# A change to a kernel

A Trainium2 kernel in raw Bass. Each change is traced through the code before it is run; then its result is given, and at the end why.

## The inputs

From the reference program:

~~~python
kernel_name = 'mk_conv_seq_d4_conv_nchw96_r2_73770f'
~~~

The reference program's inputs, by name, type and shape:

~~~text
x: float32 [8, 48, 64, 64]
L0_conv_r_m: float32 []
L0_conv_wh_m: float32 [48, 5]
L0_conv_ww_m: float32 [48, 5]
L0_conv_r_l: float32 []
L0_conv_wh_l: float32 [48, 5]
L0_conv_ww_l: float32 [48, 5]
L0_conv_w_fuse: float32 [48, 48]
L0_conv_bnf_g: float32 [48]
L0_conv_bnf_b: float32 [48]
L0_conv_bnf_m: float32 [48]
L0_conv_bnf_v: float32 [48]
L0_conv_dg_wh: float32 [48, 3]
L0_conv_dg_ww: float32 [48, 3]
L0_conv_dg_g: float32 [48]
L0_conv_dg_b: float32 [48]
L0_conv_dg_m: float32 [48]
L0_conv_dg_v: float32 [48]
L0_conv_act_a: float32 [48]
L0_conv_ca_w1: float32 [8, 48]
L0_conv_ca_g: float32 [8]
L0_conv_ca_b: float32 [8]
L0_conv_ca_m: float32 [8]
L0_conv_ca_v: float32 [8]
L0_conv_ca_a: float32 [8]
L0_conv_ca_wh: float32 [48, 8]
L0_conv_ca_ww: float32 [48, 8]
L1_conv_w_f: float32 [192, 96, 3, 3]
L1_conv_b_f: float32 [192]
L1_conv_w_b: float32 [192, 96, 3, 3]
L1_conv_b_b: float32 [192]
L1_conv_w_proj: float32 [48, 96]
L1_conv_gamma: float32 [48]
L1_conv_beta: float32 [48]
L2_conv_w_f: float32 [192, 96, 3, 3]
L2_conv_b_f: float32 [192]
L2_conv_w_b: float32 [192, 96, 3, 3]
L2_conv_b_b: float32 [192]
L2_conv_w_proj: float32 [48, 96]
L2_conv_gamma: float32 [48]
L2_conv_beta: float32 [48]
L3_conv_w1: float32 [288, 48]
L3_conv_g1: float32 [288]
L3_conv_b1: float32 [288]
L3_conv_m1: float32 [288]
L3_conv_v1: float32 [288]
L3_conv_wd: float32 [288, 1, 3, 3]
L3_conv_gd: float32 [288]
L3_conv_bd: float32 [288]
L3_conv_md: float32 [288]
L3_conv_vd: float32 [288]
L3_conv_w2: float32 [48, 288]
L3_conv_g2: float32 [48]
L3_conv_b2: float32 [48]
L3_conv_m2: float32 [48]
L3_conv_v2: float32 [48]
~~~

## The kernel

This version passes the check below. Parts that the changes do not touch are left out, as marked.

~~~python
import concourse.bass as bass
from concourse import mybir
from contextlib import ExitStack
import numpy as np
F32 = mybir.dt.float32
F32R = mybir.dt.float32r
I32 = mybir.dt.int32
ALU = mybir.AluOpType
ACT = mybir.ActivationFunctionType
AX = mybir.AxisListType
B, C, H, W = 8, 48, 64, 64
P = 128
HALF = 64
HB = B // 2
PAIRS = C // 2
BW = B * W
WP = W + 2
# ... lines 18 to 37 left out
def held(eng, value):
    return value if isinstance(value, int) else eng.snap(value)
# ... lines 40 to 43 left out
def axial_filters(nc, D, hs):
    ctx = ExitStack()
    NS = 4
    with ctx:
        sems = []
        ctx.callback(release, nc, sems)
        def sb(name, shape, dt=F32):
            return ctx.enter_context(nc.sbuf_tensor(name, shape, dt))
        def sem(name):
            sems.append(nc.alloc_semaphore(name))
            return sems[-1]
        TR = 2 * 32
        taps = sb("taps", [TR, COLS])
# ... lines 57 to 66 left out
        xc = sb("xc", [P, NS, 2, HB, H])
        stage = sb("stage", [P, NS, 2, 2, BW // 2])
        ps = [ctx.enter_context(nc.psum_tensor(f"axps{i}", [P, BW], F32)) for i in range(BANKS)]
# ... lines 70 to 76 left out
        x_in = [sem(f"a_x_in{s}") for s in range(NS)]
# ... lines 78 to 86 left out
        with nc.Block() as block:
# ... lines 88 to 91 left out
                def load(pair, s):
                    sp.dma_start(xr[:, s, :], D["x_rows"][pair]).then_inc(x_in[s], 16)
                    sp.dma_start(xc[:, s], D["x_cols"][pair].rearrange("p (a b y) -> p a b y", a=2, b=HB)
                                 ).then_inc(x_in[s], 16)
                def step(k, last=False):
                    for s in range(NS):
                        pair = held(sp, NS * k + s)
                        ahead = held(sp, NS * k + (s + NS))
                        done = held(sp, NS * k + (s + 1))
                        used = held(sp, 2 * NS * k + (2 * s + 2))
                        if not last:
                            sp.wait_ge(filtered, used)
                            load(ahead, s)
                        sp.wait_ge(staged_a, done)
                        sp.wait_ge(staged_d, done)
                        for q, name in enumerate(("mixed", "edged")):
                            sp.dma_start(D[name][pair], stage[:, s, q].rearrange("p i n -> p (i n)")).then_inc(stored[s], 16)
# ... lines 109 to 116 left out
            def _(pool):
                pool.iota(disti[:, :], [[1, SPAN]], base=-(H - 1), channel_multiplier=0).then_inc(iota_done, 1)
                pool.wait_ge(iota_done, 1)
                pool.memset(hs[32:64, H // 2:, :], 0.0).then_inc(zeroed, 1)
            @block.scalar
            def _(act):
                for n in range(0, NG, 2):
                    act.wait_ge(built, n + 1)
                    g = groups[n]
                    nc.scalar.activation(filt[:, :, g[0]:g[0] + len(g)],
                                         ps[n % BANKS][:, 0:COLS * len(g)].rearrange("p (i c) -> p c i", c=COLS),
                                         ACT.Copy).then_inc(kept_a, 1)
                def step(k):
                    for s in range(NS):
                        act.wait_ge(filtered, 2 * NS * k + 2 * s + 1)
                        wait(act, stored[s], 32 * k)
                        nc.scalar.activation(stage[:, s, :, 0, :], ps[2 * s][:, :].rearrange("p (q n) -> p q n", q=2),
                                             ACT.Copy).then_inc(staged_a, 1)
                peeled(act, PAIRS // NS, step)
# ... lines 136 to 171 left out
                def step(k, last=False):
                    for s in range(NS):
                        dve.wait_ge(filtered, 2 * NS * k + 2 * s + 2)
                        wait(dve, stored[s], 32 * k)
                        nc.vector.tensor_copy(stage[:, s, :, 1, :], ps[2 * s + 1][:, :].rearrange("p (q n) -> p q n", q=2)
                                              ).then_inc(staged_d, 1)
                        if not last:
                            copy_pair(NS * k + (s + NS), s)
# ... lines 180 to 186 left out
            def _(pe):
# ... lines 188 to 202 left out
                def step(k):
                    for s in range(NS):
                        wait(pe, x_in[s], 32 * k + 32)
                        wait(pe, pair_copied, NS * k + s + 1)
                        for i in range(2):
# ... lines 208 to 213 left out
                            for b in range(HB // 2):
                                for h in range(2):
                                    out = bank[h * HALF:(h + 1) * HALF, :].rearrange("p (q b n) -> p q b n", q=2, n=P)
                                    mm = nc.tensor.matmul(out[:, :, b, :], xc[:, s, h, i * HB // 2 + b, :],
# ... lines 218 to 221 left out
def mix_and_attend(nc, D, hs, out_rows):
    ctx = ExitStack()
    K = HALF + C
# ... lines 225 to 229 left out
    with ctx:
        sems = []
        ctx.callback(release, nc, sems)
        def sb(name, shape, dt=F32):
            return ctx.enter_context(nc.sbuf_tensor(name, shape, dt))
        def sem(name):
            sems.append(nc.alloc_semaphore(name))
            return sems[-1]
        kept = hs[:, 0:H // 2, :].rearrange("p a n -> p (a n)").rearrange("p (u n) -> p u n", n=UC)
# ... lines 239 to 256 left out
        ps = [ctx.enter_context(nc.psum_tensor(f"mxps{i}", [P, BW], F32)) for i in range(4)]
        ps_mean = ctx.enter_context(nc.psum_tensor("ps_mean", [P, BW], F32))
        ps_gate = ctx.enter_context(nc.psum_tensor("ps_gate", [P, BW], F32))
        z = mixed[:, 0:2, :].rearrange("p a n -> p (a n)").rearrange("p (a n) -> p a n", n=BW)
        gate = mixed[:, 2, 0:BW].rearrange("p (a n) -> p a n", a=2)
# ... lines 262 to 264 left out
        x_in = [sem(f"m_x_in{s}") for s in range(NL)]
# ... lines 266 to 268 left out
        added = sem("m_added")
        negs = sem("m_negs")
        done = sem("m_done")
# ... lines 272 to 288 left out
        with nc.Block() as block:
            @block.sync
            def _(sp):
# ... lines 292 to 294 left out
                def load(u, s):
                    u = held(sp, u)
                    if isinstance(u, int) and u < NL:
                        sp.wait_ge(zero_m, u + 1)
                        sp.wait_ge(zero_e, u + 1)
                    else:
                        sp.wait_ge(added, held(sp, u - (NL - 1)))
                    for q, tile in (("mixed_c", mixed), ("edged_c", edged)):
                        for h in range(2):
                            sp.dma_start(tile[h * HALF:h * HALF + C, s, :].rearrange("p (y n) -> p y n", y=UNIT),
                                         D[q][:, u, :, h, :]).then_inc(x_in[s], 16)
# ... lines 306 to 313 left out
            def _(pool):
# ... lines 315 to 342 left out
            def _(pe):
# ... lines 344 to 350 left out
                def add_columns(u, first=False):
                    pe.wait_ge(done, u + 1)
                    for j in range(UNIT):
                        mm = nc.tensor.matmul(ps_mean[:, ROW:2 * ROW], w1[0:K, :],
                                              kept[0:K, bass.ds(u, 1), j * ROW:(j + 1) * ROW].rearrange("p a n -> p (a n)"),
                                              start=(first and j == 0), stop=True, skip_group_check=True)
                    mm.then_inc(columns, 1)
# ... lines 358 to 371 left out
                for a in range(2):
                    for h in range(2):
                        lo = h * HALF
                        mm = nc.tensor.matmul(ps_gate[lo:lo + HALF, a * ROW:(a + 1) * ROW],
                                              wg[lo:lo + HALF, a, :], z[lo:lo + HALF, 2, a * ROW:(a + 1) * ROW],
                                              start=(a == 0), stop=True, skip_group_check=True)
                mm.then_inc(widened, 1)
            @block.scalar
            def _(act):
                act.wait_ge(consts, 5)
                def step(u, s):
                    t = s % 2
                    wait(act, done, u - 1)
                    for j in range(2):
                        act.wait_ge(multiplied, 2 * u + (j + 1))
                        nc.scalar.activation(scaled[:, t, j * BW:(j + 1) * BW], ps[2 * t + j][:, :], ACT.Identity,
                                             bias=shift[:, 0:1], scale=scale[:, 0:1]).then_inc(affine, 1)
                    act.wait_ge(added, u + 1)
                    nc.scalar.activation(scaled[:, t, :], total[:, t, :], ACT.Relu, scale=-1.0).then_inc(negs, 1)
# ... lines 391 to 394 left out
                nc.scalar.activation(gate, ps_gate[:, :].rearrange("p (a n) -> p a n", a=2), ACT.Sigmoid).then_inc(gated, 1)
            @block.vector
            def _(dve):
# ... lines 398 to 401 left out
                def add_rows(u):
                    dve.wait_ge(done, u + 1)
                    nc.vector.tensor_reduce(x_sums[:, bass.ds(u, 1), :].rearrange("p a n -> p (a n)"),
                                            kept[:, bass.ds(u, 1), :].rearrange("p a (n w) -> p (a n) w", w=W),
                                            AX.X, ALU.add).then_inc(summed, 1)
                def step(u, s, k):
                    t = s % 2
                    dve.wait_ge(affine, 2 * u + 2)
                    dve.wait_ge(x_in[s], 64 * k + 64)
                    nc.vector.scalar_tensor_tensor(total[:, t, :], edged[:, s, :], scale[:, 1:2], scaled[:, t, :],
                                                   ALU.mult, ALU.add).then_inc(added, 1)
                    if not (isinstance(u, int) and u == 0):
                        add_rows(u - 1)
                    dve.wait_ge(negs, u + 1)
                    nc.vector.scalar_tensor_tensor(kept[:, bass.ds(u, 1), :].rearrange("p a n -> p (a n)"), scaled[:, t, :],
                                                   slope[:, 0:1], total[:, t, :], ALU.mult, ALU.add).then_inc(done, 1)
                for u in range(NL):
                    step(u, u, 0)
                with dve.Fori(1, UNITS // NL) as k:
                    for s in range(NL):
                        step(k * NL + s, s, k)
                add_rows(UNITS - 1)
                dve.wait_ge(normed, 1)
                nc.vector.tensor_scalar(z[:, 1, :], z[:, 0, :], 0.0, cs[:, 2:3], ALU.min, ALU.mult).then_inc(zneg, 1)
                dve.wait_ge(zneg, 1)
                nc.vector.tensor_tensor(z[:, 2, :], z[:, 0, :], z[:, 1, :], ALU.add).then_inc(zdone, 1)
                dve.wait_ge(gated, 1)
                def by_column(u):
                    rows = kept[:, bass.ds(u, 1), :].rearrange("p a (y n) -> p (a y) n", y=UNIT)
                    nc.vector.tensor_tensor(rows, rows, gate[:, 1, :].unsqueeze(1).broadcast_to([P, UNIT, ROW]),
                                            ALU.mult).then_inc(times_w, 1)
                def by_row(u):
                    rows = kept[:, bass.ds(u, 1), :].rearrange("p a (n w) -> p (a n) w", w=W)
                    a_h = gate[:, 0, :].rearrange("p (u n) -> p u n", u=UNITS)
                    dve.wait_ge(times_w, u + 1)
                    nc.vector.tensor_tensor(rows, rows, a_h[:, bass.ds(u, 1), :].rearrange("p a n -> p (a n)").unsqueeze(2)
                                            .broadcast_to([P, UNIT * HB, W]), ALU.mult).then_inc(times_h, 1)
                by_column(0)
                with dve.Fori(1, UNITS) as u:
                    by_column(u)
                    by_row(u - 1)
                by_row(UNITS - 1)
def lstm_scans(nc, D, hs, rows_in, weights, tag):
# ... lines 445 to 450 stand in the diff
        sems = []
        ctx.callback(release, nc, sems)
        def sb(name, shape, dt=F32):
            return ctx.enter_context(nc.sbuf_tensor(name + tag, shape, dt))
# ... lines 455 to 642 stand in the diff
                    step(k)
                step(H // 2 - 1, last=True)
def project_and_norm(nc, D, hs, rows_in, rows_out, weights, params, tag):
    ctx = ExitStack()
    K = HALF + C
    HH = H // 2
    UNIT = 4
    with ctx:
        sems = []
        ctx.callback(release, nc, sems)
        def sb(name, shape, dt=F32):
            return ctx.enter_context(nc.sbuf_tensor(name + tag, shape, dt))
        def sem(name):
            sems.append(nc.alloc_semaphore(name + tag))
            return sems[-1]
        w = sb("pw", [K, HALF])
        par = sb("ppar", [P, 2])
        sumdif = sb("sumdif", [P, 2, P])
        stats = sb("stats", [P, HH, 6])
        mv = sb("mv", [P, 2])
        tot = sb("tot", [P, 4])
        tmp = sb("ptmp", [P, 6])
        cs = sb("pcs", [P, 2])
        ps = [ctx.enter_context(nc.psum_tensor(f"pps{i}" + tag, [P, BW], F32)) for i in range(BANKS - 1)]
        ps_stat = ctx.enter_context(nc.psum_tensor("ps_stat" + tag, [P, BW], F32))
        NB = BANKS - 1
        loaded = sem("p_loaded")
        cleared = sem("p_cleared")
        projected = sem("projected")
        kept = sem("y_kept")
# ... lines 673 to 681 left out
        with nc.Block() as block:
            @block.sync
            def _(sp):
                sp.dma_start(w[:, :], D[weights]).then_inc(loaded, 16)
                sp.dma_start(par[:, :], D[params]).then_inc(loaded, 16)
                sp.dma_start(sumdif[:, :, :], D["sum_dif"]).then_inc(loaded, 16)
                for y in range(0, HH, UNIT):
                    sp.wait_ge(projected, y + UNIT)
                    for h in range(2):
                        sp.dma_start(hs[h * HALF:h * HALF + C, HH + y:HH + y + UNIT, :],
                                     rows_in[h * HH + y:h * HH + y + UNIT].rearrange("y c n -> c y n")).then_inc(r_in, 16)
                for y in range(0, HH, UNIT):
                    sp.wait_ge(valued, y + UNIT)
                    for h in range(2):
                        sp.dma_start(rows_out[h * HH + y:h * HH + y + UNIT].rearrange("y c n -> c y n"),
                                     hs[h * HALF:h * HALF + C, y:y + UNIT, :]).then_inc(stored, 16)
                sp.wait_ge(stored, 32 * (HH // UNIT))
            @block.gpsimd
            def _(pool):
                pool.memset(tmp[:, 5:6], -0.5).then_inc(cleared, 1)
                pool.wait_ge(cleared, 1)
                pool.wait_ge(steps, 2)
                pool.tensor_tensor(tmp[:, 1:2], tmp[:, 0:1], tmp[:, 5:6], ALU.pow).then_inc(steps, 1)
                pool.wait_ge(steps, 3)
                pool.tensor_tensor(cs[:, 0:1], tmp[:, 1:2], par[:, 0:1], ALU.mult).then_inc(steps, 1)
                pool.wait_ge(steps, 4)
                pool.tensor_tensor(tmp[:, 2:3], tot[:, 0:1], cs[:, 0:1], ALU.mult).then_inc(steps, 1)
                pool.wait_ge(steps, 5)
                pool.tensor_tensor(cs[:, 1:2], par[:, 1:2], tmp[:, 2:3], ALU.subtract).then_inc(consts, 1)
            @block.tensor
            def _(pe):
                pe.wait_ge(loaded, 48)
                for y in range(HH):
                    if y >= NB:
                        pe.wait_ge(kept, y - NB + 1)
                    for h in range(2):
                        mm = nc.tensor.matmul(ps[y % NB][h * HALF:(h + 1) * HALF, :], w[:, :], hs[0:K, y + h * HH, :],
                                              start=True, stop=True)
                    mm.then_inc(projected, 1)
                pe.wait_ge(aggregated, 1)
                for a in range(2):
                    mm = nc.tensor.matmul(ps_stat[:, 2 * a:2 * a + 2], sumdif[:, a, :], mv[:, :],
                                          start=(a == 0), stop=True, skip_group_check=True)
                mm.then_inc(shared, 1)
            @block.scalar
            def _(act):
                for y in range(HH):
                    act.wait_ge(projected, y + 1)
                    nc.scalar.activation(hs[:, y, :], ps[y % NB][:, :], ACT.Copy).then_inc(kept, 1)
                act.wait_ge(consts, 1)
                def step(y):
                    row = hs[0:K, bass.ds(y, 1), :].rearrange("p a n -> p (a n)")
                    nc.scalar.activation(row, row, ACT.Relu, bias=cs[0:K, 1:2], scale=cs[0:K, 0:1]).then_inc(normed, 1)
                with act.Fori(0, HH) as y:
                    step(y)
            @block.vector
            def _(dve):
# ... lines 739 to 750 left out
                def step(y):
                    row, x = (hs[0:K, bass.ds(y + n, 1), :].rearrange("p a n -> p (a n)") for n in (0, HH))
                    dve.wait_ge(normed, y + 1)
                    nc.vector.tensor_tensor(row, row, x, ALU.add).then_inc(valued, 1)
                with dve.Fori(0, HH) as y:
                    step(y)
def inverted_residual(nc, D, rows_in, out):
    ctx = ExitStack()
    K = HALF + C
    Q = 32
    SETS = 2
    BLK = 4
    NBLK = H // BLK
    RING = 16
    XRING = 5
    EPB = 5
    PRO = 2 * EPB
    ORDER = [(dy, dx) for dy in (0, -1, 1) for dx in range(3)]
    with ctx:
        sems = []
        ctx.callback(release, nc, sems)
        def sb(name, shape, dt=F32):
            return ctx.enter_context(nc.sbuf_tensor(name, shape, dt))
        def sem(name):
            sems.append(nc.alloc_semaphore(name))
            return sems[-1]
# ... lines 777 to 796 left out
        to = sb("b_to", [P, 4, 1])
# ... lines 798 to 801 left out
        xs = sb("b_xs", [P, XRING, 2, BW])
# ... lines 803 to 808 left out
        dw = [ctx.enter_context(nc.psum_tensor(f"b_dw{i}", [P, BW], F32)) for i in range(BLK)]
        ex = [ctx.enter_context(nc.psum_tensor(f"b_ex{i}", [P, BW], F32)) for i in range(2)]
        ys = [ctx.enter_context(nc.psum_tensor(f"b_ys{i}", [P, BW], F32)) for i in range(2)]
        loaded = sem("b_loaded")
        cleared = sem("b_cleared")
# ... lines 814 to 821 left out
        x_in = [sem(f"b_x_in{s}") for s in range(XRING)]
# ... lines 823 to 839 left out
        def targets(k, n):
# ... lines 841 to 843 left out
            first = BLK * k + 1
# ... lines 845 to 849 left out
        with nc.Block() as block:
            @block.sync
            def _(sp):
                def load_x(k):
                    s = k % XRING
                    rows = rows_in[BLK * k:BLK * k + BLK].rearrange("(p h) c n -> h c p n", h=2)
# ... lines 856 to 915 left out
            def _(pe):
# ... lines 917 to 939 left out
                def depthwise(k, g):
# ... lines 941 to 946 left out
                    for n, (dy, dx) in enumerate(ORDER):
                        for i in range(BLK):
                            for j in range(BLK):
# ... lines 950 to 954 left out
                                mm = nc.tensor.matmul(dw[r][j * Q:(j + 1) * Q, :], diag[i * Q:(i + 1) * Q, g, 3 * dy + 3 + dx, :],
# ... lines 956 to 969 left out
                def reduce_rest(k, p):
                    for q in range(QUARTERS):
                        for h in range(2):
                            mm = nc.tensor.matmul(ys[p][h * HALF:(h + 1) * HALF, q * QB * W:(q + 1) * QB * W],
# ... lines 974 to 982 left out
                for k in range(NBLK):
                    more = k + 2 < NBLK
# ... lines 985 to 1009 left out
            def _(act):
                def keep(k, n, halves):
# ... lines 1012 to 1027 left out
                for k in range(NBLK):
                    more = k + 2 < NBLK
# ... lines 1030 to 1039 left out
            def _(dve):
# ... lines 1041 to 1050 left out
                def keep(k, n):
# ... lines 1052 to 1073 left out
                def taps(k, some):
                    for n in some:
                        dy, dx = ORDER[n]
                        src = hid_r[:, BLK * k + 1 + dy:BLK * k + 1 + dy + BLK, :, dx:dx + W].rearrange("p r b w -> p (r b) w")
                        weight = wds[:, 2, 3 * dy + 3 + dx:3 * dy + 4 + dx]
                        if n == 0:
                            if k:
                                dve.wait_ge(squashed_r, k)
                            ahead = EPB * (min(k + 1, NBLK - 1) + 1) - 1
# ... lines 1083 to 1096 left out
                def finish(k, p):
# ... lines 1098 to 1100 left out
                    nc.vector.scalar_tensor_tensor(o[:, k % 2, p, :], ys[p][:, :], bias_o[:, 0:1], xs[:, k % XRING, p, :],
                                                   ALU.add, ALU.add).then_inc(final, 1)
# ... lines 1103 to 1116 left out
def build(nc, D, out):
    ctx = ExitStack()
    with ctx:
        hs_ctx = ctx.enter_context(ExitStack())
        hs = hs_ctx.enter_context(nc.sbuf_tensor("hs", [P, H, BW], F32))
        mixed = nc.dram_tensor("mixed", (PAIRS, P, BW), F32, kind="Internal").ap()
        edged = nc.dram_tensor("edged", (PAIRS, P, BW), F32, kind="Internal").ap()
        D = dict(D, mixed=mixed, edged=edged)
        for q in ("mixed", "edged"):
            D[q + "_c"] = D[q].rearrange("k (a u y) (h n) -> (k a) u y h n", a=2, y=4, h=2)
        rows = [nc.dram_tensor(f"rows{i}", (H, C, BW), F32, kind="Internal").ap() for i in range(3)]
        axial_filters(nc, D, hs)
        mix_and_attend(nc, D, hs, rows[0].rearrange("(u y) c (h n) -> u c y h n", y=4, h=2))
        for n, layer in enumerate(("l1", "l2")):
# ... lines 1131 to 1134 left out
def halves(rows, n=HALF):
    rows = np.asarray(rows)
# ... lines 1137 to 1140 left out
def layout(inputs):
# ... lines 1142 to 1144 left out
    A = {}
# ... lines 1146 to 1149 left out
    for h in range(2):
        ay, ey, x_cols = slice(0, PAIRS), slice(PAIRS, YCOLS), slice(YCOLS, COLS)
        rows = table[32 * h:32 * h + TAPS]
        rows[0:5, ay] = L["wh_m"][h::2].T
        rows[5:10, ay] = L["wh_l"][h::2].T
        rows[10, ay] = 2.0
        rows[10, ey] = 1.0
# ... lines 1157 to 1159 left out
            rows[5:10, x_cols] = L["ww_l"].T
        else:
            rows[11:14, x_cols] = L["dg_ww"].T
    A["tap_table"] = table
    consts = np.zeros((2 * 32, 2), f)
    for lo in (0, 32):
        consts[lo:lo + TAPS, 0] = OFFSETS
        consts[lo:lo + TAPS, 1] = 1.0
        consts[lo:lo + 5, 1] = L["r_m"]
        consts[lo + 5:lo + 10, 1] = L["r_l"]
    A["tap_consts"] = consts
    wf = np.zeros((P, P), f)
    for lo in (0, HALF):
        wf[lo:lo + C, lo:lo + C] = L["w_fuse"].T
    A["w_fuse_T"] = wf
    A["mix_params"] = halves(np.stack([L[k] for k in ("bnf_g", "bnf_b", "bnf_m", "bnf_v", "dg_g", "dg_b", "dg_m", "dg_v", "act_a")], 1))
    w1 = np.zeros((P, P), f)
    for lo in (0, HALF):
        w1[lo:lo + C, lo:lo + 8] = L["ca_w1"].T
    A["ca_w1_T"] = w1
    wg = np.zeros((8, 2, HALF), f)
    wg[:, 0, 0:C] = L["ca_wh"].T
    wg[:, 1, 0:C] = L["ca_ww"].T
    A["ca_wg_T"] = halves(wg)
    A["ca_params"] = halves(np.stack([L[k] for k in ("ca_g", "ca_b", "ca_m", "ca_v", "ca_a")], 1))
# ... lines 1185 to 1199 stand in the diff
        A[layer + "_proj_T"] = wp
        A[layer + "_params"] = halves(np.stack([Q["gamma"], Q["beta"]], 1))
    Q = {k[8:]: v for k, v in g.items() if k.startswith("L3_conv_")}
    def sets(rows):
        return np.stack([rows[0:P], rows[P:2 * P], np.concatenate([rows[2 * P:]] * QUARTERS)], 1)
    w1 = np.zeros((HALF + C, HID), f)
    w1[0:C] = w1[HALF:] = Q["w1"].T
    Q4 = 4
    quads = np.arange(P).reshape(Q4, REST)
    order = [np.concatenate([quads[(j - r) % Q4] for j in range(Q4)]) for r in range(Q4)]
    w2 = np.zeros((P, 2 * Q4 + QUARTERS, HALF), f)
    for r in range(Q4):
        for g in range(2):
            w2[:, 2 * r + g, 0:C] = Q["w2"].T[g * P + order[r]]
    for q in range(QUARTERS):
        own = slice(q * REST, (q + 1) * REST)
        w2[own, 2 * Q4 + q, 0:C] = Q["w2"][:, 2 * P:].T
    A["b_w1_T"] = w1
    A["b_w2_T"] = w2
    A["b_bn1"] = np.broadcast_to(np.stack([Q["g1"], Q["v1"]]), (HALF + C, 2, HID))
    bn2 = np.ones((P, 2, HALF), f)
    bn2[:, :, 0:C] = np.stack([Q["g2"], Q["v2"]])
    A["b_bn2"] = bn2
    A["b_wd"] = sets(Q["wd"].reshape(HID, 9))
    A["b_bn_hid"] = np.stack([sets(Q[p + "1"]) for p in "gbmv"], 1)
    A["b_bn_dep"] = np.stack([sets(Q[p + "d"]) for p in "gbmv"], 1)
# ... lines 1226 to 1231 stand in the diff
        sd[p, 1, p], sd[p, 1, (p + HALF) % P] = 0.5, -0.5
    A["sum_dif"] = sd
    return {k: np.ascontiguousarray(v) for k, v in A.items()}
def kernel(**inputs):
    import concourse.bacc as bacc
    from concourse.bass_utils import run_bass_kernel_spmd
    nc = bacc.Bacc("TRN2", target_bir_lowering=False, num_devices=1)
    arrays = layout(inputs)
    D = {k: nc.dram_tensor("in_" + k, a.shape, mybir.dt.from_np(a.dtype), kind="ExternalInput").ap() for k, a in arrays.items()}
    out = nc.dram_tensor("out_rows", (H, C, B, W), F32, kind="ExternalOutput").ap()
    build(nc, D, out)
    r = run_bass_kernel_spmd(nc, [{"in_" + k: a for k, a in arrays.items()}], core_ids=[0])
    return np.ascontiguousarray(r.results[0]["out_rows"].transpose(2, 1, 0, 3))
~~~

## The check

Each version is built for the chip and then run in the instruction-level simulator with its race detector on. The run must end, and the outputs must be finite and agree with the reference within bounds. A version can fail by a data race, a semaphore race, a deadlock, NaN or inf, wrong values, a read of memory that it has not written, or a refusal by the build. The simulator fills memory that was never written with NaN and refuses most reads of bytes that still belong to an earlier tile. The race detector takes semaphore waits and drains, with what follows from them, as order. Queue order serves between TensorE's matmuls and transposes, except in the row-tile case below; on another engine it does not order a compute instruction's write after an earlier compute instruction's read, whatever the distance. It also counts as data races, when nothing orders them, two engines on one PSUM bank and 32-partition quadrant, reads included; two matmuls from different row tiles of one tiling mode into one bank and quadrant; and two Pool instructions in which different Q7 cores both read or both write the same 16 partitions, the cores being counted from each operand's start partition. A wait on an engine's compute instruction covers its earlier compute instructions. Most reads of SBUF or PSUM bytes last written under another tensor's name are refused, padding included.

## Change 1, to the kernel above

~~~diff
--- before.py
+++ after.py
@@ -445,6 +445,9 @@
     ctx = ExitStack()
     near, far = (0, HALF), (HALF, 0)
     K = HALF + C
+    GAP = HALF - C
+    FLAT = B * WP
+    LEAD = 2
     PART = HB * W
     parts = [slice(j * PART, (j + 1) * PART) for j in range(2)]
     with ctx:
@@ -455,188 +458,251 @@
         def sem(name):
             sems.append(nc.alloc_semaphore(name + tag))
             return sems[-1]
-        NW = 2 * 2 * 3 * K
-        w = sb("w", [K, NW])
-        w_hi = sb("w_hi", [K, 2, 2, 3, K], F32R)
-        w_lo = sb("w_lo", [K, 2, 2, 3, K], F32R)
+        NCH = 7
+        NW = 2 * NCH * 2 * K
+        WROWS = -(-NW // BW)
+        raw = hs[:, H // 2:H // 2 + WROWS, :].rearrange("p a n -> p (a n)")[:, 0:NW]
+        w = sb("w", [P, 2, NCH, 2, K], F32R)
+        mask = sb("mask", [P, 2, 2])
         xf = sb("xf", [P, 2, BW])
-        xh = sb("xh", [P, 2, 2, 2, B, WP], F32R)
+        xs = sb("xs", [P, 2, FLAT + 2 * LEAD], F32R)
+        xh = sb("xh", [P, 2, 2, 2, FLAT], F32R)
+        xc = sb("xc", [P, 2, 2, FLAT], F32R)
         gate_if = sb("gate_if", [P, 2, BW])
-        gate_g = sb("gate_g", [P, 2, BW])
-        keep = sb("keep", [P, 2, BW])
-        add = sb("add", [P, 2, BW])
+        gate_o = sb("gate_o", [P, 2, BW])
+        keep = sb("keep", [P, BW])
         cell = ctx.enter_context(nc.psum_tensor("cell" + tag, [P, 2, BW], F32))
         tanh_c = ctx.enter_context(nc.psum_tensor("tanh_c" + tag, [P, 2, BW], F32))
         ps = [[ctx.enter_context(nc.psum_tensor(f"gates{d}{m}" + tag, [P, BW], F32)) for m in range(2)] for d in range(2)]
         w_loaded = sem("w_loaded")
-        w_split = sem("w_split")
-        cleared = [sem(f"cleared{d}") for d in range(2)]
-        x_in = [[sem(f"x_in{d}{s}") for s in range(2)] for d in range(2)]
-        x_hi = [sem(f"x_hi{d}") for d in range(2)]
+        w_hi = sem("w_hi")
+        w_ready = sem("w_ready")
+        cleared = sem("cleared")
+        x_in = [sem(f"x_in{s}") for s in range(2)]
+        x_hi = sem("x_hi")
         x_lo = [sem(f"x_lo{d}") for d in range(2)]
+        x_spread = [[sem(f"x_spread{d}{s}") for s in range(2)] for d in range(2)]
         gates = [[sem(f"gates_if{d}"), sem(f"gates_go{d}")] for d in range(2)]
         sig_if = [sem(f"sig_if{d}") for d in range(2)]
         tanh_g = [sem(f"tanh_g{d}") for d in range(2)]
+        sig_o = [sem(f"sig_o{d}") for d in range(2)]
         tanhs = [sem(f"tanhs{d}") for d in range(2)]
         kept = [sem(f"kept{d}") for d in range(2)]
         added = [sem(f"added{d}") for d in range(2)]
         cells = [sem(f"cells{d}") for d in range(2)]
         h_hi = [sem(f"h_hi{d}") for d in range(2)]
+        h_copy = [sem(f"h_copy{d}") for d in range(2)]
         h_full = [sem(f"h_full{d}") for d in range(2)]
         h_lo = [sem(f"h_lo{d}") for d in range(2)]
-        def clear(eng, ops, d):
-            ops.memset(xh[:, d].bitcast(F32), 0.0).then_inc(cleared[d], 1)
-            eng.wait_ge(cleared[d], 1)
-            ops.memset(xh[32:64, d, :, 0].bitcast(F32), 1.0).then_inc(cleared[d], 1)
-            eng.wait_ge(cleared[d], 2)
-            ops.memset(xh[32:C, d, :, 0].bitcast(F32), 0.0).then_inc(cleared[d], 1)
+        LO, HI = 0, 1
+        SPREAD = 48
+        def padded(ap):
+            return ap.rearrange("p (b w) -> p b w", b=B)
+        def inner(ap):
+            return padded(ap)[:, :, 1:W + 1]
+        def wide(ap):
+            return ap.rearrange("p (b w) -> p b w", b=B)
+        def x_rows(r, rows):
+            return xs[rows, r, LEAD:LEAD + FLAT]
         with nc.Block() as block:
             @block.sync
             def _(sp):
-                sp.dma_start(w[:, :], D[weights]).then_inc(w_loaded, 16)
-                def load(row, d, s):
-                    sp.dma_start(xf[far[d]:far[d] + C, s, :], rows_in[row]).then_inc(x_in[d][s], 16)
+                sp.dma_start(raw, D[weights]).then_inc(w_loaded, 16)
+                sp.dma_start(mask[:, :, :], D["l_mask"]).then_inc(w_loaded, 16)
+                def load(row_f, row_b, r):
+                    sp.dma_start(xf[far[0]:far[0] + C, r, :], rows_in[row_f]).then_inc(x_in[r], 16)
+                    sp.dma_start(xf[far[1]:far[1] + C, r, :], rows_in[row_b]).then_inc(x_in[r], 16)
+                def spread(d, s):
+                    for a in range(2):
+                        some = x_rows(s, slice(far[d] + a * GAP, far[d] + (a + 1) * GAP))
+                        sp.dma_start(xh[a * HALF + C:(a + 1) * HALF, d, s, :, :], some.unsqueeze(1).broadcast_to([GAP, 2, FLAT])
+                                     ).then_inc(x_spread[d][s], 16)
+                    rest = xs[far[d] + 2 * GAP:far[d] + C, s, LEAD - 1:LEAD - 1 + FLAT]
+                    shifts = bass.AP(rest.tensor, rest.offset, [list(rest.ap[0]), [1, 3], [0, 2], [1, FLAT]])
+                    taps = xc[0:6 * GAP, d, s, :].rearrange_multi_partition("(p t c) n -> p t c n", t=3, c=2)
+                    sp.dma_start(taps, shifts).then_inc(x_spread[d][s], 16)
+                sp.wait_ge(cleared, 1)
+                for r in range(2):
+                    load(r, H - 1 - r, r)
+                sp.wait_ge(cleared, 4)
                 for s in range(2):
-                    load(s, 0, s)
-                    load(H - 1 - s, 1, s)
-                with sp.Fori(0, H // 2 - 1) as k:
+                    sp.wait_ge(x_hi, s + 1)
+                    for d in range(2):
+                        spread(d, s)
+                sp.wait_ge(x_lo[0], 1)
+                sp.wait_ge(x_lo[1], 1)
+                load(2, H - 3, 0)
+                def step(k, more=2):
                     for s in range(2):
-                        row_f = sp.snap(2 * k + s + 2)
-                        row_b = sp.snap(k * -2 + (H - 3 - s))
-                        done = sp.snap(2 * k + s + 1)
-                        sp.wait_ge(x_lo[0], done)
-                        load(row_f, 0, s)
-                        sp.wait_ge(x_lo[1], done)
-                        load(row_b, 1, s)
+                        if s < more:
+                            sp.wait_ge(x_lo[0], held(sp, 2 * k + (s + 2)))
+                            sp.wait_ge(x_lo[1], held(sp, 2 * k + (s + 2)))
+                            load(held(sp, 2 * k + (s + 3)), held(sp, k * -2 + (H - 4 - s)), 1 - s)
+                        sp.wait_ge(x_hi, held(sp, 2 * k + (s + 3)))
+                        for d in range(2):
+                            sp.wait_ge(gates[d][1], held(sp, 2 * k + (s + 1)))
+                            spread(d, s)
+                with sp.Fori(0, H // 2 - 2) as k:
+                    step(k)
+                step(H // 2 - 2, more=1)
             @block.gpsimd
             def _(pool):
-                clear(pool, pool, 1)
-                def step(k, last=False):
-                    for s in range(2):
-                        for d in range(2):
-                            if d:
-                                state_lo(2 * k + s, 2 * k + s, 0, s)
-                            elif s:
-                                state_lo(2 * k, k * -2 + (H - 1), 1, 0)
-                            elif not (isinstance(k, int) and k == 0):
-                                state_lo(2 * k - 1, k * -2 + H, 1, 1)
-                            if not last:
-                                split_lo(2 * k + s + 2, d, s)
+                pool.memset(xf[32:64, :, :], 0.0).then_inc(cleared, 1)
+                pool.memset(xs[:, :, :].bitcast(F32), 0.0).then_inc(cleared, 1)
                 def state_lo(t, row, d, s):
                     n = near[d]
                     pool.wait_ge(h_full[d], t + 1)
                     pool.wait_ge(h_hi[d], t + 2)
                     whole = hs[n:n + C, bass.ds(row, 1), :].rearrange("p a (b w) -> p (a b) w", b=B)
-                    pool.tensor_tensor(xh[n:n + C, d, 1 - s, 1, :, 1:W + 1], whole,
-                                       xh[n:n + C, d, 1 - s, 0, :, 1:W + 1].bitcast(F32), ALU.subtract).then_inc(h_lo[d], 1)
+                    pool.tensor_tensor(inner(xh[n:n + C, d, 1 - s, LO, :]), whole,
+                                       inner(xh[n:n + C, d, 1 - s, HI, :]).bitcast(F32), ALU.subtract).then_inc(h_lo[d], 1)
                 def split_lo(t, d, s):
-                    pool.wait_ge(x_hi[d], t + 1)
-                    pool.tensor_tensor(xh[far[d]:far[d] + C, d, s, 1, :, 1:W + 1],
-                                       xf[far[d]:far[d] + C, s, :].rearrange("p (b w) -> p b w", b=B),
-                                       xh[far[d]:far[d] + C, d, s, 0, :, 1:W + 1].bitcast(F32),
-                                       ALU.subtract).then_inc(x_lo[d], 1)
+                    f = far[d]
+                    pool.wait_ge(x_hi, t + 1)
+                    if not (isinstance(t, int) and t < 2):
+                        pool.wait_ge(gates[d][1], t - 1)
+                    pool.tensor_tensor(inner(xh[f:f + C, d, s, HI, :]), wide(xf[f:f + C, s, :]),
+                                       inner(x_rows(s, slice(f, f + C))).bitcast(F32), ALU.subtract).then_inc(x_lo[d], 1)
+                pool.wait_ge(cleared, 4)
                 for s in range(2):
                     for d in range(2):
                         split_lo(s, d, s)
-                step(0)
-                with pool.Fori(1, H // 2 - 1) as k:
+                def step(k, last=False):
+                    for s in range(2):
+                        for d in range(2):
+                            if not last:
+                                split_lo(2 * k + (s + 2), d, s)
+                            if not last or s == 0:
+                                state_lo(2 * k + s, 2 * k + s if d == 0 else k * -2 + (H - 1 - s), d, s)
+                with pool.Fori(0, H // 2 - 1) as k:
                     step(k)
                 step(H // 2 - 1, last=True)
             @block.tensor
             def _(pe):
-                pe.wait_ge(w_split, 2)
+                pe.wait_ge(w_ready, 4)
+                pe.wait_ge(cleared, 4)
                 with pe.Fori(0, H // 2) as k:
                     for s in range(2):
                         for d in range(2):
-                            pe.wait_ge(x_lo[d], 2 * k + s + 1)
-                            pe.wait_ge(h_hi[d], 2 * k + s + 1)
-                            def taps(m, weight, part, first, last):
+                            def chunk(m, q, tile, lo, first=False, last=False):
+                                return nc.tensor.matmul(ps[d][m][0:K, :], w[:, d, q, m, :], padded(tile)[:, :, lo:lo + W],
+                                                        start=first, stop=last)
+                            pe.wait_ge(x_spread[d][s], SPREAD * k + SPREAD)
+                            pe.wait_ge(sig_if[d], 2 * k + (s + 1))
+                            pe.wait_ge(sig_o[d], 2 * k + (s + 1))
+                            pe.wait_ge(cells[d], 2 * k + (s + 1))
+                            for m in range(2):
+                                chunk(m, 0, xc[:, d, s, :], 1, first=True)
+                            pe.wait_ge(x_lo[d], 2 * k + (s + 1))
+                            pe.wait_ge(h_hi[d], 2 * k + (s + 1))
+                            for m in range(2):
                                 for t in range(3):
-                                    mm = nc.tensor.matmul(ps[d][m][0:K, :], weight[:, d, m, t, :],
-                                                          xh[0:K, d, s, part, :, t:t + W],
-                                                          start=(first and t == 0), stop=(last and t == 2))
-                                return mm
+                                    chunk(m, 1 + t, xh[:, d, s, HI, :], t)
+                            pe.wait_ge(h_copy[d], 2 * k + (s + 1))
+                            pe.wait_ge(h_lo[d], 2 * k + (s + 1))
                             for m in range(2):
-                                taps(m, w_hi, 0, True, False)
-                                taps(m, w_lo, 0, False, False)
-                            pe.wait_ge(h_lo[d], 2 * k + s + 1)
-                            for m in range(2):
-                                taps(m, w_hi, 1, False, True).then_inc(gates[d][m], 1)
+                                for t in range(3):
+                                    mm = chunk(m, 4 + t, xh[:, d, s, LO, :], t, last=(t == 2))
+                                mm.then_inc(gates[d][m], 1)
             @block.scalar
             def _(act):
+                act.wait_ge(cleared, 4)
                 for d in range(2):
-                    act.wait_ge(cleared[d], 3)
-                def split_hi(k, d, s):
-                    act.wait_ge(x_in[d][s], 16 * k + 16)
-                    nc.scalar.activation(xh[far[d]:far[d] + C, d, s, 0, :, 1:W + 1],
-                                         xf[far[d]:far[d] + C, s, :].rearrange("p (b w) -> p b w", b=B),
-                                         ACT.Copy).then_inc(x_hi[d], 1)
-                for s in range(2):
-                    for d in range(2):
-                        split_hi(0, d, s)
+                    act.wait_ge(h_hi[d], 1)
+                    act.wait_ge(cells[d], 1)
+                def split_hi(t, r):
+                    act.wait_ge(x_in[r], 16 * t - 16 * r + 32)
+                    if not (isinstance(t, int) and t < 2):
+                        for d in range(2):
+                            act.wait_ge(x_spread[d][r], (t - r) * (SPREAD // 2))
+                            act.wait_ge(x_lo[d], t - 1)
+                    nc.scalar.activation(inner(x_rows(r, slice(0, K))), wide(xf[0:K, r, :]), ACT.Copy).then_inc(x_hi, 1)
+                def copy_state(t, d, s):
+                    n, f = near[d], far[d]
+                    act.wait_ge(h_hi[d], t + 1)
+                    nc.scalar.activation(inner(xh[f:f + C, d, s, LO, :]), inner(xh[n:n + C, d, s, HI, :]).bitcast(F32),
+                                         ACT.Copy).then_inc(h_copy[d], 1)
+                for r in range(3):
+                    split_hi(r, r % 2)
+                copy_state(0, 0, 0)
+                def step(k, more=2, last=False):
+                    for s in range(2):
+                        for d in range(2):
+                            n, f = near[d], far[d]
+                            act.wait_ge(gates[d][0], 2 * k + (s + 1))
+                            nc.scalar.activation(gate_if[0:K, d, :], ps[d][0][0:K, :], ACT.Sigmoid).then_inc(sig_if[d], 1)
+                            act.wait_ge(gates[d][1], 2 * k + (s + 1))
+                            nc.scalar.activation(ps[d][1][n:n + C, :], ps[d][1][n:n + C, :], ACT.Tanh).then_inc(tanh_g[d], 1)
+                            nc.scalar.activation(gate_o[f:f + C, d, :], ps[d][1][f:f + C, :], ACT.Sigmoid).then_inc(sig_o[d], 1)
+                            if d == 0:
+                                copy_state(2 * k + s, 1, s)
+                            elif not (last and s == 1):
+                                copy_state(2 * k + (s + 1), 0, 1 - s)
+                            act.wait_ge(cells[d], 2 * k + (s + 2))
+                            for j, part in enumerate(parts):
+                                nc.scalar.activation(tanh_c[f:f + C, j, 0:PART], cell[f:f + C, j, 0:PART],
+                                                     ACT.Tanh).then_inc(tanhs[d], 1)
+                        if s < more:
+                            split_hi(2 * k + (s + 3), 1 - s)
+                with act.Fori(0, H // 2 - 2) as k:
+                    step(k)
+                step(H // 2 - 2, more=1)
+                step(H // 2 - 1, more=0, last=True)
+            @block.vector
+            def _(dve):
+                nc.vector.memset(xh[:, :, :, :, :].bitcast(F32), 0.0).then_inc(cleared, 1)
+                nc.vector.memset(xc[96:128, :, :, :].bitcast(F32), 1.0).then_inc(cleared, 1)
+                for d in range(2):
+                    f = far[d]
+                    nc.vector.memset(cell[f:f + C, :, 0:PART], 0.0).then_inc(cells[d], 1)
+                dve.wait_ge(w_loaded, 32)
+                per_d = NCH * 2 * K
+                for d in range(2):
+                    nc.vector.tensor_copy(w[:, d].rearrange("p a b c -> p (a b c)"), raw[:, d * per_d:(d + 1) * per_d]
+                                          ).then_inc(w_hi, 1)
+                for d in range(2):
+                    dve.wait_ge(w_hi, d + 1)
+                    for q, chunks in enumerate((slice(0, 1), slice(1, 4))):
+                        part = w[:, d, chunks].rearrange("p a b c -> p (a b c)")
+                        whole = raw[:, d * per_d + chunks.start * 2 * K:d * per_d + chunks.stop * 2 * K]
+                        nc.vector.scalar_tensor_tensor(part, part.bitcast(F32), mask[:, d, q:q + 1], whole, ALU.mult, ALU.add
+                                                       ).then_inc(w_ready, 1)
+                for d in range(2):
+                    nc.vector.memset(keep[near[d]:near[d] + C, :], 0.0).then_inc(h_hi[d], 1)
+                dve.wait_ge(cleared, 4)
+                for d in range(2):
+                    nc.vector.memset(gate_if[0:K, d, :], 0.0).then_inc(sig_if[d], 1)
+                    nc.vector.memset(gate_o[far[d]:far[d] + C, d, :], 0.0).then_inc(sig_o[d], 1)
+                    nc.vector.memset(keep[near[d]:near[d] + C, :], 0.0).then_inc(h_lo[d], 1)
                 def step(k, last=False):
                     for s in range(2):
                         for d in range(2):
                             n, f = near[d], far[d]
-                            act.wait_ge(gates[d][0], 2 * k + s + 1)
-                            nc.scalar.activation(gate_if[0:K, d, :], ps[d][0][0:K, :], ACT.Sigmoid).then_inc(sig_if[d], 1)
-                            act.wait_ge(gates[d][1], 2 * k + s + 1)
-                            nc.scalar.activation(gate_g[n:n + C, d, :], ps[d][1][n:n + C, :], ACT.Tanh).then_inc(tanh_g[d], 1)
-                            nc.scalar.activation(gate_g[f:f + C, d, :], ps[d][1][f:f + C, :], ACT.Sigmoid).then_inc(tanh_g[d], 1)
-                            if not last:
-                                split_hi(k + 1, d, s)
-                            for j, part in enumerate(parts):
-                                act.wait_ge(cells[d], 4 * k + 2 * s + (j + 3))
-                                nc.scalar.activation(tanh_c[f:f + C, j, 0:PART], cell[f:f + C, j, 0:PART],
-                                                     ACT.Tanh).then_inc(tanhs[d], 1)
-                with act.Fori(0, H // 2 - 1) as k:
-                    step(k)
-                step(H // 2 - 1, last=True)
-            @block.vector
-            def _(dve):
-                clear(dve, nc.vector, 0)
-                for d in range(2):
-                    for j in range(2):
-                        nc.vector.memset(cell[far[d]:far[d] + C, j, 0:PART], 0.0).then_inc(cells[d], 1)
-                dve.wait_ge(w_loaded, 16)
-                flat_hi = w_hi[:, :, :, :, :].rearrange("p a b c n -> p (a b c n)")
-                flat_lo = w_lo[:, :, :, :, :].rearrange("p a b c n -> p (a b c n)")
-                nc.vector.tensor_copy(flat_hi, w[:, :]).then_inc(w_split, 1)
-                dve.wait_ge(w_split, 1)
-                nc.vector.tensor_tensor(flat_lo, w[:, :], flat_hi.bitcast(F32), ALU.subtract).then_inc(w_split, 1)
-                for d in range(2):
-                    dve.wait_ge(cleared[d], 3)
-                for d in range(2):
-                    nc.vector.memset(keep[:, d, :], 0.0).then_inc(h_hi[d], 1)
-                    nc.vector.memset(add[:, d, :], 0.0).then_inc(h_lo[d], 1)
-                def step(k, last=False):
-                    for s in range(2):
-                        for d in range(2):
-                            n, f = near[d], far[d]
-                            dve.wait_ge(cells[d], 4 * k + 2 * s + 2)
-                            dve.wait_ge(sig_if[d], 2 * k + s + 1)
-                            nc.vector.tensor_tensor(keep[n:n + C, d, :].rearrange("p (j n) -> p j n", j=2),
+                            dve.wait_ge(sig_if[d], 2 * k + (s + 2))
+                            dve.wait_ge(cells[d], 2 * k + (s + 1))
+                            nc.vector.tensor_tensor(keep[n:n + C, :].rearrange("p (j n) -> p j n", j=2),
                                                     gate_if[f:f + C, d, :].rearrange("p (j n) -> p j n", j=2),
                                                     cell[f:f + C, :, 0:PART], ALU.mult).then_inc(kept[d], 1)
-                            dve.wait_ge(tanh_g[d], 4 * k + 2 * s + 1)
-                            nc.vector.tensor_tensor(add[n:n + C, d, :], gate_if[n:n + C, d, :], gate_g[n:n + C, d, :],
+                            dve.wait_ge(tanh_g[d], 2 * k + (s + 1))
+                            nc.vector.tensor_tensor(ps[d][1][n:n + C, :], gate_if[n:n + C, d, :], ps[d][1][n:n + C, :],
                                                     ALU.mult).then_inc(added[d], 1)
-                            dve.wait_ge(kept[d], 2 * k + s + 1)
-                            dve.wait_ge(added[d], 2 * k + s + 1)
+                            dve.wait_ge(kept[d], 2 * k + (s + 1))
+                            dve.wait_ge(added[d], 2 * k + (s + 1))
+                            nc.vector.tensor_tensor(cell[f:f + C, :, 0:PART], keep[n:n + C, :].rearrange("p (j n) -> p j n", j=2),
+                                                    ps[d][1][n:n + C, :].rearrange("p (j n) -> p j n", j=2), ALU.add
+                                                    ).then_inc(cells[d], 1)
+                            dve.wait_ge(sig_o[d], 2 * k + (s + 2))
                             for j, part in enumerate(parts):
-                                nc.vector.tensor_tensor(cell[f:f + C, j, 0:PART], keep[n:n + C, d, part],
-                                                        add[n:n + C, d, part], ALU.add).then_inc(cells[d], 1)
-                            for j, part in enumerate(parts):
-                                dve.wait_ge(tanhs[d], 4 * k + 2 * s + (j + 1))
-                                hi = nc.vector.tensor_tensor(xh[n:n + C, d, 1 - s, 0, j * HB:(j + 1) * HB, 1:W + 1],
-                                                             gate_g[f:f + C, d, part].rearrange("p (b w) -> p b w", b=HB),
+                                dve.wait_ge(tanhs[d], 4 * k + (2 * s + j + 1))
+                                hi = nc.vector.tensor_tensor(padded(xh[n:n + C, d, 1 - s, HI, :])[:, j * HB:(j + 1) * HB, 1:W + 1],
+                                                             gate_o[f:f + C, d, part].rearrange("p (b w) -> p b w", b=HB),
                                                              tanh_c[f:f + C, j, 0:PART].rearrange("p (b w) -> p b w", b=HB),
                                                              ALU.mult)
                             hi.then_inc(h_hi[d], 1)
                             row = 2 * k + s if d == 0 else k * -2 + (H - 1 - s)
                             whole = hs[n:n + C, bass.ds(row, 1), :].rearrange("p a n -> p (a n)")
                             nc.vector.tensor_tensor(whole.rearrange("p (j n) -> p j n", j=2),
-                                                    gate_g[f:f + C, d, :].rearrange("p (j n) -> p j n", j=2),
+                                                    gate_o[f:f + C, d, :].rearrange("p (j n) -> p j n", j=2),
                                                     tanh_c[f:f + C, :, 0:PART],
                                                     ALU.mult).then_inc(h_full[d], 1)
                 with dve.Fori(0, H // 2 - 1) as k:
@@ -1185,15 +1251,25 @@
     for layer in ("l1", "l2"):
         Q = {k[8:]: v for k, v in g.items() if k.startswith(layer.upper() + "_conv_")}
         K = HALF + C
-        w = np.zeros((K, 2, 2, 3, K), f)
+        gap = HALF - C
+        w = np.zeros((P, 2, 7, 2, K), f)
         for d, (wd, bd, near, far) in enumerate(((Q["w_f"], Q["b_f"], 0, HALF), (Q["w_b"], Q["b_b"], HALF, 0))):
             mid = wd[:, :, 1, :].reshape(4, C, 2 * C, 3)
             for m, (a, b) in enumerate(((0, 1), (2, 3))):
                 for gate, col in ((a, near), (b, far)):
-                    w[near:near + C, d, m, :, col:col + C] = mid[gate, :, C:].transpose(1, 2, 0)
-                    w[far:far + C, d, m, :, col:col + C] = mid[gate, :, :C].transpose(1, 2, 0)
-                    w[C, d, m, 1, col:col + C] = bd.reshape(4, C)[gate]
-        A[layer + "_w"] = w.reshape(K, -1)
+                    cols = slice(col, col + C)
+                    x_w, h_w = mid[gate, :, :C], mid[gate, :, C:]
+                    for t in range(3):
+                        for base in (1, 4):
+                            w[near:near + C, d, base + t, m, cols] = h_w[:, :, t].T
+                            w[C:HALF, d, base + t, m, cols] = x_w[:, 0:gap, t].T
+                            w[HALF + C:P, d, base + t, m, cols] = x_w[:, gap:2 * gap, t].T
+                        w[far:far + C, d, 1 + t, m, cols] = x_w[:, :, t].T
+                        w[far:far + C, d, 4 + t, m, cols] = h_w[:, :, t].T
+                        for c in range(2):
+                            w[2 * t + c:6 * gap:6, d, 0, m, cols] = x_w[:, 2 * gap:, t].T
+                    w[6 * gap:6 * gap + 2, d, 0, m, cols] = bd.reshape(4, C)[gate]
+        A[layer + "_w"] = w.reshape(P, -1)
         wp = np.zeros((K, HALF), f)
         wp[0:C, 0:C] = Q["w_proj"][:, 0:C].T
         wp[HALF:K, 0:C] = Q["w_proj"][:, C:].T
@@ -1226,6 +1302,12 @@
     A["b_bn_rows"] = np.stack([np.stack([Q[p + "d"][g * P + order[r]] for r in range(Q4) for g in range(2)], 1) for p in "gbmv"], 1)
     A["b_bn_out"] = halves(np.stack([Q[p + "2"] for p in "gbmv"], 1))[:, :, None]
     A["b_eye"] = np.tile(np.eye(REST, dtype=f), (Q4, 1))
+    lows = np.zeros((P, 2, 2), f)
+    lows[1:3 * (HALF - C) * 2 + 2:2, :, 0] = -1.0
+    for d, far in ((0, HALF), (1, 0)):
+        lows[:, d, 1] = -1.0
+        lows[far:far + C, d, 1] = 0.0
+    A["l_mask"] = lows
     sd = np.zeros((P, 2, P), f)
     for p in range(P):
         sd[p, 0, p] = sd[p, 0, (p + HALF) % P] = 0.5
~~~

### Trace

1. The diff, in order:
   - Constants GAP=16, FLAT=528 and LEAD=2.
   - New tiles `w`, `mask`, `xf`, `xs`, `xh`, `xc`, `gate_o` and `keep`. `raw` is a view of `hs` rows 32 to 38.
   - `gate_g` and `add` go. Their values move into `ps[d][1]`.
   - Semaphores: `cleared` becomes one shared semaphore. `x_hi` and `x_in[s]` are shared by both directions. `x_spread`, `sig_o`, `h_copy`, `w_hi` and `w_ready` are new.
   - SP: new preamble, `spread` DMAs and a load schedule.
   - Pool: two memsets, `split_lo`, `state_lo`.
   - PE: 7 chunks per gate pair.
   - ACT: `split_hi` over both directions, `copy_state`, in-place Tanh.
   - DVE: memsets, weight split, cell update in PSUM.
   - Host: weights of 128 rows, and `l_mask`.

2. Space. `w` is 2·7·2·112·4=12544 B, `xf` 4096, `xs` 4256, `xh` 16896, `xc` 8448, the two gate tiles 8192, `keep` 2048 and `mask` 16, about 56.5 KB. `hs` takes 131072 B. The sum is about 187.6 KB, under the roughly 208 KiB that the Trainium skill's SBUF page leaves usable. PSUM: `cell` 2 banks, `tanh_c` 2, `ps` 4, which fills all 8.

3. Weights. NW=3136, so WROWS=7 and `raw` fits in hs[32:39]. The DMA writes it under the name `hs`. `dve.wait_ge(w_loaded, 32)` covers both DMAs. `w_hi` is awaited before each in-place split. PE waits `w_ready` 4, the total. A state write to hs row 32 follows gates that follow `w_ready`. This closes.

4. Arithmetic of the chunks. Chunk 0 rows 6p+2t+c hold x channels 32 to 47 in three taps. The mask has −1 on odd rows 1 to 97, so c=1 carries whole minus high, and rows 96 and 97 carry the bias against the 1.0 of `xc[96:128]`. Chunks 1 to 3 give h_hi·w_lo, x_hi·w_lo for channels 0 to 31, and x_lo·w in the far rows, whose mask is 0. Chunks 4 to 6 give h_lo·w, the copied h_hi·w_hi, and x_hi·w_hi. For tap t, `xc` column b·66+1+w comes from xs[1+t+b·66+1+w] = LEAD+b·66+w+t, which matches `xh`. The largest index is 1+2+528=531 of 532. The products agree with the old split.

5. The destination `rearrange_multi_partition("(p t c) n -> p t c n", ...)`. Does it mis-address? The Trainium skill's DMA page warns of a non-leading dimension that steps whole partitions, with an exemption for destinations walked through a shape register. How this helper lowers is not shown, so the verdict does not rest on it.

6. PSUM sharing. Tanh writes `ps[d][1][n:n+C]` in place, then DVE writes its product there after `tanh_g`. Meanwhile ACT reads rows f:f+C for the Sigmoid. For d=0 the near rows 0 to 47 are quadrants 0 and 1, and the far rows 64 to 111 are quadrants 2 and 3. They are disjoint. Each DVE instruction has one PSUM tensor input (`ps` or `cell`/`tanh_c`), as the PSUM page requires. PE restarts these banks only after `sig_if`, `sig_o` and `cells` at 2k+s+1, so its start waits for the last readers.

7. Steady handshakes. t=0: `sig_if` is 1 from the seed, PE runs, `gates`=1, ACT sets `sig_if`=2, and DVE waits 2k+s+2=2. `cells` goes 1 to 2, and ACT waits 2. A middle trip, k=10, s=1: DVE waits `sig_if` 23, and PE of that step waits 22. `x_spread` has three DMAs of 16, so 48 per use, and PE waits 48k+48. `split_hi(t, r)` waits `x_in[r]` at 32, 32, 64 for t=0, 1, 2, matching two loads each, and `x_spread` at (t−r)·24=48 for t=2. Last: `step(30, more=1)` loads row 63 in s=0, and `step(31)` neither loads nor splits. `copy_state` gives d=0 its initial copy plus 63 more, and d=1 64. PE needs 64 of each. `h_lo` has 1 seed plus 63. No cycle appears.

8. WAR on `xh`. `spread(d, s)` for the next use waits `gates[d][1]` at 2k+s+1. `split_lo` waits t−1. Both cover PE's reads of slot s. `state_lo` and `copy_state` write the slot read one step earlier, behind `h_hi` or `gates`. `keep` is now single, with d on separate partitions, and its rewrite waits on `cells`.

9. The preamble of `cleared`. Pool: `pool.memset(xf[32:64, :, :], 0.0).then_inc(cleared, 1)`, then the `xs` memset with another. DVE, with no wait before them: `nc.vector.memset(xh[...]...).then_inc(cleared, 1)` and the `xc` memset with another. Four increments come from two unordered engines. The waits for 4 take the total and are safe. SP, however, has `sp.wait_ge(cleared, 1)` followed by `load(r, H - 1 - r, r)`.

10. Which increment meets that 1? Either Pool's first (xf cleared) or DVE's first (`xh` cleared). Nothing orders the two engines before it. The SP DMAs of `raw` and `mask` do not involve either. If DVE's increment arrives first, SP loads `xf[far[1]:far[1] + C]`, partitions 0 to 47, while Pool may still be zeroing partitions 32 to 63. Partitions 32 to 47 would be written by both. No other wait stands between Pool's memset and this DMA.

11. On a plausible schedule Pool is first: 1024 elements per partition against 4224 for DVE. The values would then come out right, yet the wait remains one that different increments can meet, and that holds on every schedule. The removed code kept one `cleared[d]` per engine, so its partial waits were unambiguous.

12. Weighing: the wait for 1 on the two-engine semaphore `cleared` is met at the start, before any gate. The overlap on `xf[32:48]` is its consequence. The remaining handshakes close, and the multi-partition DMA stays undecided. The forecast is a semaphore race at `sp.wait_ge(cleared, 1)`, with a plain data race on `xf` as the next most likely report.

Verdict before the run: it fails with a semaphore race (chance of passing: 10 in 100).

### Result

The version was refused by the build.

~~~text
ValueError: only gpsimd can initiate dmas that cast (dtypes that differ, or float32r to float32r), but attempted to cast in_=AP(tensor=SBTensorHandle(name='xs_l1', shape=VecI64([128, 2, 532]), dtype=dt.float32r, base_partition=0, manual_sbuf_range=None, manual_base_name=None, donated_from=None), offset=68098, ap=[[1064, 16], [0, 2], [1, 528]], const_val=None, runtime_checks=(), dep_tracking_offset=None) to out=AP(tensor=SBTensorHandle(name='xh_l1', shape=VecI64([128, 2, 2, 2, 528]), dtype=dt.float32r, base_partition=0, manual_sbuf_range=None, manual_base_name=None, donated_from=None), offset=202752, ap=[[4224, 16], [528, 2], [1, 528]], const_val=None, runtime_checks=(), dep_tracking_offset=None)
  line 1197, in build: lstm_scans(nc, D, hs, rows[n], layer + "_w", "_" + layer)
  line 508, in lstm_scans: @block.sync
  line 531, in _: spread(d, s)
  line 518, in spread: sp.dma_start(xh[a * HALF + C:(a + 1) * HALF, d, s, :, :], some.unsqueeze(1).broadcast_to([GAP, 2, FLAT])
~~~

## Trying a fix

The message refuses a DMA from `xs_l1` to `xh_l1`, float32r to float32r, which counts as a cast and is left to gpsimd. Input offset 68098 is 64·1064+2, partition `far[0]` at LEAD; output offset 202752 is 48·4224, partition C: the first `sp.dma_start` in the added `spread`. The `taps` DMA has the same slip, and its destination is a MultiPartitionAP, where `dma_start` needs an AP. `xs` is already rounded, so F32 views on both ends suffice. Six plain DMAs, with chunk 0's weight and mask rows ordered (t c p), replace the multi-partition view. Two preamble faults follow: step 9's wait for 1, and Pool's adjacent memsets, where cores 0 and 2 write partitions 32 to 47.

~~~diff
--- before.py
+++ after.py
@@ -496,5 +496,5 @@
         h_lo = [sem(f"h_lo{d}") for d in range(2)]
         LO, HI = 0, 1
-        SPREAD = 48
+        SPREAD = 128
         def padded(ap):
             return ap.rearrange("p (b w) -> p b w", b=B)
@@ -515,15 +515,15 @@
                 def spread(d, s):
                     for a in range(2):
-                        some = x_rows(s, slice(far[d] + a * GAP, far[d] + (a + 1) * GAP))
-                        sp.dma_start(xh[a * HALF + C:(a + 1) * HALF, d, s, :, :], some.unsqueeze(1).broadcast_to([GAP, 2, FLAT])
+                        some = x_rows(s, slice(far[d] + a * GAP, far[d] + (a + 1) * GAP)).bitcast(F32)
+                        sp.dma_start(xh[a * HALF + C:(a + 1) * HALF, d, s, :, :].bitcast(F32), some.unsqueeze(1).broadcast_to([GAP, 2, FLAT])
                                      ).then_inc(x_spread[d][s], 16)
-                    rest = xs[far[d] + 2 * GAP:far[d] + C, s, LEAD - 1:LEAD - 1 + FLAT]
-                    shifts = bass.AP(rest.tensor, rest.offset, [list(rest.ap[0]), [1, 3], [0, 2], [1, FLAT]])
-                    taps = xc[0:6 * GAP, d, s, :].rearrange_multi_partition("(p t c) n -> p t c n", t=3, c=2)
-                    sp.dma_start(taps, shifts).then_inc(x_spread[d][s], 16)
-                sp.wait_ge(cleared, 1)
+                    for t in range(3):
+                        rest = xs[far[d] + 2 * GAP:far[d] + C, s, LEAD - 1 + t:LEAD - 1 + t + FLAT].bitcast(F32)
+                        for c in range(2):
+                            lo = (2 * t + c) * GAP
+                            sp.dma_start(xc[lo:lo + GAP, d, s, :].bitcast(F32), rest).then_inc(x_spread[d][s], 16)
+                sp.wait_ge(cleared, 4)
                 for r in range(2):
                     load(r, H - 1 - r, r)
-                sp.wait_ge(cleared, 4)
                 for s in range(2):
                     sp.wait_ge(x_hi, s + 1)
@@ -548,5 +548,5 @@
             @block.gpsimd
             def _(pool):
-                pool.memset(xf[32:64, :, :], 0.0).then_inc(cleared, 1)
+                pool.memset(xf[:, :, :], 0.0).then_inc(cleared, 1)
                 pool.memset(xs[:, :, :].bitcast(F32), 0.0).then_inc(cleared, 1)
                 def state_lo(t, row, d, s):
@@ -1268,5 +1268,5 @@
                         w[far:far + C, d, 4 + t, m, cols] = h_w[:, :, t].T
                         for c in range(2):
-                            w[2 * t + c:6 * gap:6, d, 0, m, cols] = x_w[:, 2 * gap:, t].T
+                            w[(2 * t + c) * gap:(2 * t + c + 1) * gap, d, 0, m, cols] = x_w[:, 2 * gap:, t].T
                     w[6 * gap:6 * gap + 2, d, 0, m, cols] = bd.reshape(4, C)[gate]
         A[layer + "_w"] = w.reshape(P, -1)
@@ -1304,5 +1304,7 @@
     A["b_eye"] = np.tile(np.eye(REST, dtype=f), (Q4, 1))
     lows = np.zeros((P, 2, 2), f)
-    lows[1:3 * (HALF - C) * 2 + 2:2, :, 0] = -1.0
+    for t in range(3):
+        lows[(2 * t + 1) * (HALF - C):(2 * t + 2) * (HALF - C), :, 0] = -1.0
+    lows[6 * (HALF - C) + 1, :, 0] = -1.0
     for d, far in ((0, HALF), (1, 0)):
         lows[:, d, 1] = -1.0
~~~

F32 views leave no cast. Each use now has eight DMAs, 8·16=128, which `SPREAD` gives PE, and ACT's (t−r)·64 keeps step. Host rows (2t+c)·16+p match the destinations, with mask −1 on each c=1 block and on row 97. All waits on `cleared` take the total, and no memset waits on a load. Both Pool memsets now start at partition 0. The risks are a count up to 4096 and another hidden race; a pass seems more likely than not. Chance of passing: 70 in 100.

The patched version failed with a data race.

~~~text
RaceCondition: Single-core race (core 0)
WRITE(keep_l1) without proper synchronization with prior op WRITE(keep_l1) which is DVE instruction #329, but this WRITE is only synchronized with DVE instructions through #324.
Prior Instruction I-2214 : DVE Memset out=[dt.float32@keep_l1_set:[[512, 48], [1, 512]]] mode=Const constant=0  update:S[h_hi0_l1]++1
Current Instruction I-2219 : DVE Memset out=[dt.float32@keep_l1_set:[[512, 48], [1, 512]]] mode=Const constant=0  update:S[h_lo0_l1]++1
~~~

### A second try, on top of the first

The run shows the first try's refusal gone; a fault of the change that the refusal hid now shows. In the DVE preamble, `nc.vector.memset(keep[near[d]:near[d] + C, :], 0.0)` stands twice: once with `h_hi[d]`, once with `h_lo[d]`. For d=0 the prior write is I-2214, DVE instruction #329, which raises `h_hi0_l1`; the current write is I-2219, which raises `h_lo0_l1`. Both cover the same 48 partitions of 512 elements. Between them stands only `dve.wait_ge(cleared, 4)`, which orders DVE through #324, an earlier instruction. The change set it off: the removed code seeded `h_lo` through the separate tile `add`. The second memset has to wait for the first, and `h_hi[d]` already announces it. Inside the loop, the wait mends d=1 as well.

~~~diff
--- before.py
+++ after.py
@@ -674,4 +674,5 @@
                     nc.vector.memset(gate_if[0:K, d, :], 0.0).then_inc(sig_if[d], 1)
                     nc.vector.memset(gate_o[far[d]:far[d] + C, d, :], 0.0).then_inc(sig_o[d], 1)
+                    dve.wait_ge(h_hi[d], 1)
                     nc.vector.memset(keep[near[d]:near[d] + C, :], 0.0).then_inc(h_lo[d], 1)
                 def step(k, last=False):
~~~

The wait is met by DVE's own earlier memset, so it cannot block, and later `h_hi[d]` increments follow it. The first product into `keep` waits `sig_if` 2, which follows PE's wait for the `h_lo` seed, so that rewrite is ordered too. The other rewrites of `keep`, `xs`, `xh` and the gate tiles follow waits that cover their last users. A further race in the steady loop or wrong values remain possible; a pass is more likely. Chance of passing: 77 in 100.

The patched version passed the check.

The pass bears out the two patches together, for the check; the patched version was not run on a chip. The `cleared` and `xf` hunks were not tested alone. SP's first loads now wait for all four memsets, and six DMAs replace one. "which orders DVE through #324" is false: `cleared` covers DVE's first two memsets; counting compute instructions back from #329, #324 is the second weight `tensor_copy`, under `w_hi`. "no memset waits on a load" holds for the four memsets that raise `cleared`, not for the seeds of `keep`, `gate_if` and `gate_o`, which follow `dve.wait_ge(w_loaded, 32)`. Nothing printed shows what `rearrange_multi_partition` returns, so the first try's statement that `dma_start` would not take it was not tested. Both seeds of `keep` write 0.0, and the first product overwrites `keep` before anything reads it, so the last patch adds the order that the check asks for and changes no value.

## Why change 1 failed

The Trainium skill's DMA page gives the deciding rule: a float32r source is read as float32, so a float32r destination always casts, and a cast is SWDGE only. Before the change, SP in `lstm_scans` filled only the float32 tiles `w` and `xf`.

The second fault rests on what the detector takes as order: between the two DVE writes of the same bytes it found no wait or drain that covers the first. Separate tiles `keep` and `add` had spared the seeds that.

On a chip. The build refuses this version, so no program exists and nothing reaches a chip.

The trace in hindsight. Step 5 stopped short. Of the `spread` DMAs it looked only at the last one's destination, for partition addressing, and no step set operand dtypes against the issuing engine. The declarations of `xs`, `xh` and `xc` with `F32R`, beside `sp.dma_start`, show the cast.

The hazard of steps 9 to 11 is in the code: `sp.wait_ge(cleared, 1)` can be met by Pool's or DVE's increment. Step 12 ranked it first, and that forecast was wrong: a build refusal precedes any run. The patched version waits for all four increments. Step 9 listed Pool's two memsets without setting their start partitions, 32 and 0, against the Q7 cores; the patched version starts both at 0.

Step 8's `keep` "on separate partitions" holds: every access to it uses `near[d]`, partitions 0 to 47 or 64 to 111. Its "its rewrite waits on `cells`" holds for the loop but passes over the preamble, where the `h_hi` and `h_lo` seeds write the same partitions. That was the race the first try met.

Step 1 lists `xf` as new, though its declaration does not change, and sends all of `gate_g` into `ps[d][1]`: only the Tanh rows stay there, while the Sigmoid of the far rows goes to `gate_o`. Step 4's "largest index is 1+2+528=531" is one too high: the last of 528 elements is number 527, so the largest index is 530, and the bound of 532 still holds.

To carry over. When a change adds a DMA, check both operands' dtypes against the issuing queue: dtypes that differ are a cast, a float32r source is read as float32, so any float32r destination casts too, and only GpSimd may issue a cast. When it also folds two tiles into one, look for a wait before the second seed write that covers the first, even on one engine.
